# A change to a kernel

A Trainium2 kernel in raw Bass. Each change is traced through the code before it is run; then its result is given, and at the end why.

## The inputs

From the reference program:

~~~python
kernel_name = 'mk_flamingo_gated_d1_seqx_r4_5454b6'
~~~

The reference program's inputs, by name, type and shape:

~~~text
x: float32 [16, 128, 512]
ctx_512: float32 [16, 128, 128]
g_xattn: float32 [1]
g_ffn: float32 [1]
L0_xattn_Wc: float32 [512, 512]
L0_xattn_bc: float32 [512]
L0_ffn_gate_w: float32 [16, 512]
L0_ffn_w1: float32 [16, 128, 512]
L0_ffn_w2: float32 [16, 512, 128]
L0_ffn_w3: float32 [16, 128, 512]
L0_ffn_ws_gate: float32 [512, 512]
L0_ffn_ws_up: float32 [512, 512]
L0_ffn_ws_down: float32 [512, 512]
L0_ffn_shared_gate_w: float32 [1, 512]
~~~

## The kernel

This version passes the check below. Parts that the changes do not touch are left out, as marked.

~~~python
from contextlib import ExitStack
import concourse.bass as bass
from concourse import mybir
F32 = mybir.dt.float32
F32R = mybir.dt.float32r
BF16 = mybir.dt.bfloat16
I32 = mybir.dt.int32
U32 = mybir.dt.uint32
ALU = mybir.AluOpType
ACT = mybir.ActivationFunctionType
AX = mybir.AxisListType
P = 128
B = 16
D = 512
DC = D // P
NG = 4
HG = 4
HD = 32
H = NG * HG
E = 16
I = 128
IS = 512
IC = IS // P
TOPK = 2
NT = B * P * TOPK // P + E - 1
EPS = 1e-5
MACRO = 512
NM = B * P // MACRO
TM = MACRO // P
LAG = 3
RING = 4
FLOOR = 0.5 - 0.5 / P
def need(eng, sem, value):
    if isinstance(value, int) and value <= 0:
        return
    eng.wait_ge(sem, value)
def flamingo_block(nc, x, ctx, g_xattn, g_ffn, wc_t, bc, gate_t, sgate_t, w13_t, w2_t, wsg_t, wsu_t, wsd_t,
# ... lines 38 to 43 left out
    with ExitStack() as stack:
        def sb(name, shape, dt=F32):
            return stack.enter_context(nc.sbuf_tensor(name, shape, dt))
        def sem(name):
            return stack.enter_context(nc.semaphore(name))
        xs = sb("xs", [P, B, D])
        xnT = sb("xnT", [P, DC, B * P])
        experts_at = nc.sbuf_base
# ... lines 52 to 56 left out
        ws_down = sb("ws_down", [P, IC, D])
        shared_at = nc.sbuf_base
        shared = sb("shared", [P, 4 * D])
        gathered_at = nc.sbuf_base
        gathered = sb("gathered", [P, RING, D])
# ... lines 62 to 72 left out
        silu_c = sb("silu_c", [P, 2, I])
        hid = sb("hid", [P, 2, I])
        hidT = sb("hidT", [P, 2, P])
        wc = gathered[:, 0:HG, :]
        wc_high = nc.alloc_sbuf_tensor_at("wc_high", [P, HG, D], F32R, offset=shared_at)
        wc_low = nc.alloc_sbuf_tensor_at("wc_low", [P, HG, D], F32R, offset=experts_at)
        oT_parts = nc.alloc_sbuf_tensor_at("oT_parts", [P, 2, 2, D], F32R, offset=experts_at + HG * D * 4)
        used = [HG * D + 4 * D]
        def own(n, dt=F32):
            a = experts[:, used[0]:used[0] + n]
            used[0] += n
            return a if dt == F32 else a.bitcast(dt)
        qT = own(2 * D).rearrange("p (u n) -> p u n", u=2)
        ctxs = own(2 * P).rearrange("p (u n) -> p u n", u=2)
        ctx_rep = own(D)
        k_diag = own(NG * HG * P)
        v_pad = own(2 * NG * (P + HD)).rearrange("p (u g c) -> p u g c", u=2, g=NG)
        probs = own(H * P)
        probsT = own(NG * D).rearrange("p (g n) -> p g n", g=NG)
        xn = own(2 * D).rearrange("p (u n) -> p u n", u=2)
        xn2 = own(2 * D).rearrange("p (u n) -> p u n", u=2)
        bias_out = own(D)
        neg_max = own(H)
# ... lines 96 to 102 left out
        used[0] = E * DC * 2 * I
# ... lines 104 to 115 left out
        before = own(E * E)
# ... lines 117 to 123 left out
        iota_p = own(P)
        own_p = own(1)
        slot_hot = logitsT.bitcast(BF16).rearrange("p (n s) -> p n s", n=TOPK * B)
        tile_hot = own(TOPK * B * NT).bitcast(BF16).rearrange("p (n w t) -> p n w t", n=TOPK * B, w=2)
        token_f = own(NT)
        passed = own(NT * E)
        expert_f = own(NT)
# ... lines 131 to 139 left out
        bank = [stack.enter_context(nc.psum_tensor(f"bank{i}", [P, 512], F32)) for i in range(8)]
        turn = [bank[4], bank[5]]
        out_bank, wc_bank = bank[6], bank[7]
# ... lines 143 to 145 left out
        shared_loaded = sem("shared_loaded")
        x_loaded = sem("x_loaded")
        ctx_loaded = sem("ctx_loaded")
# ... lines 149 to 156 left out
        st2, mv2, ve2, rs2, xn2s = (sem(n) for n in ("st2", "mv2", "ve2", "rs2", "xn2s"))
        xb_done = sem("xb_done")
        ctx_replicated = sem("ctx_replicated")
        v_padded = sem("v_padded")
        xT_done, qT_saved = sem("xT_done"), sem("qT_saved")
        kT_done, kT_saved = sem("kT_done"), sem("kT_saved")
        scored, maxed, exped, inverted, normed = (sem(n) for n in ("scored", "maxed", "exped", "inverted", "normed"))
        pT_done = sem("pT_done")
        pT_saved = [sem(f"pT_saved{g}") for g in range(NG)]
        pv_done, oT_high, oT_low = sem("pv_done"), sem("oT_high"), sem("oT_low")
        wc_highs, wc_lows = sem("wc_highs"), sem("wc_lows")
        pads_zeroed = sem("pads_zeroed")
        wc_done, x1_done = sem("wc_done"), sem("x1_done")
        x2T_done, x2T_saved = sem("x2T_done"), sem("x2T_saved")
        logits_done, logits_saved, logits_turned = (sem(n) for n in ("logits_done", "logits_saved", "logits_turned"))
# ... lines 172 to 191 left out
                  for n, eng in (("sp", nc.sync), ("pool", nc.gpsimd), ("pe", nc.tensor), ("dve", nc.vector))}
        block = stack.enter_context(nc.Block())
        def apart(eng):
            eng.sem_inc(waited[eng.engine], 1)
        def batch_steps(eng, step):
            for i in range(LAG + 1):
                step(i, i % 2)
            with eng.Fori(0, (B - LAG - 3) // 2) as k:
                for u in range(2):
                    step(k * 2 + (LAG + 1 + u), u)
            for i in range(B - 2, B + LAG):
                step(i, i % 2)
        def has(i, back):
            return 0 <= i - back < B if isinstance(i, int) else True
        def tile_steps(eng, step, last=NT + 2):
            turns = NT // (2 * RING)
            for t in range(RING):
                step(t, t, 0)
            with eng.Fori(0, turns) as k:
                for n in range(2 * RING):
                    step(k * (2 * RING) + (RING + n), n % RING, k * 2 + (1 + n // RING))
            for t in range(RING * (2 * turns + 1), last):
                step(t, t % RING, t // RING)
        def tile_has(t, back):
            return 0 <= t - back < NT if isinstance(t, int) else True
        @block.sync
        def _(sp):
            def load_batch(b, u):
                need(sp, x_loaded, b * 16)
                apart(sp)
                sp.dma_start(xs[:, bass.ds(b, 1), :],
                             x_tiles[bass.ds(b, 1)].rearrange("a p d -> p a d")).then_inc(x_loaded, 16)
                need(sp, ctx_loaded, b * 16)
                apart(sp)
                need(sp, ctx_replicated, b - 1)
                need(sp, v_padded, b - 1)
                apart(sp)
                sp.dma_start(ctxs[:, u:u + 1, :],
                             ctx_tiles[bass.ds(b, 1)].rearrange("a p d -> p a d")).then_inc(ctx_loaded, 16)
            def store_xn2(b, u):
                need(sp, xn2s, b + 1)
                apart(sp)
                need(sp, xn2_stored, b * 16)
                apart(sp)
                sp.dma_start(xn_tiles[bass.ds(b, 1)].rearrange("a p d -> p a d"),
                             xn2[:, u:u + 1, :]).then_inc(xn2_stored, 16)
            def step(i, u):
                if has(i, -2):
                    load_batch(i + 2, u)
                if has(i, 3):
                    store_xn2(i - 3, 1 - u)
            load_batch(0, 0)
            with nc.allow_non_contiguous_dma(reason="the gates"):
                sp.dma_start(tanh_g[:, 0:1], g_xattn.rearrange("(a o) -> a o", a=1).to_broadcast([P, 1])).then_inc(loaded, 16)
                sp.dma_start(tanh_g[:, 1:2], g_ffn.rearrange("(a o) -> a o", a=1).to_broadcast([P, 1])).then_inc(loaded, 16)
                sp.dma_start(bias_out, bc.rearrange("(a o) -> a o", a=1).to_broadcast([P, D])).then_inc(loaded, 16)
                sp.dma_start(gates[:, :, 0:E], gate_t.rearrange("(c p) e -> p c e", p=P)).then_inc(loaded, 16)
                sp.dma_start(gates[:, :, E:E + 1], sgate_t.rearrange("(c p) e -> p c e", p=P)).then_inc(loaded, 16)
            sp.dma_start(wc, wc_t.rearrange("(j p) n -> p j n", p=P)).then_inc(wc_loaded, 16)
            load_batch(1, 1)
            sp.dma_start(ws_gate[:, :, :], wsg_t.rearrange("(c p) n -> p c n", p=P)).then_inc(shared_loaded, 16)
            sp.dma_start(ws_up[:, :, :], wsu_t.rearrange("(c p) n -> p c n", p=P)).then_inc(shared_loaded, 16)
            sp.dma_start(ws_down[:, :, :], wsd_t.rearrange("(c p) n -> p c n", p=P)).then_inc(shared_loaded, 16)
            batch_steps(sp, step)
            sp.wait_ge(logits_turned, 1)
            sp.wait_ge(xn2_stored, 16 * B)
            sp.dma_start(experts[:, 0:E * DC * 2 * I], w13_t).then_inc(w13_loaded, 16)
            sp.wait_ge(experts_done, 1)
            sp.dma_start(experts[:, E * DC * 2 * I:], w2_t).then_inc(w2_loaded, 16)
            def store_y(t, n, r):
                need(sp, y_saved, t + 1)
                apart(sp)
                sp.dma_start(y_slots[bass.ds(t, 1)].rearrange("a p d -> p a d"),
                             y_sb[:, n % 2:n % 2 + 1, :]).then_inc(y_stored[n % 2], 16)
            tile_steps(sp, store_y, NT)
            for b in range(B):
                sp.wait_ge(added2, b + 1)
                sp.wait_ge(x1s_done, b + 1)
                sp.dma_start(out_tiles[b], xs[:, b, :]).then_inc(out_stored, 16)
            sp.wait_ge(out_stored, 16 * B)
        @block.gpsimd
        def _(pool):
# ... lines 274 to 282 left out
            def inverse_root(out_, in_, started, done, b):
                need(pool, started, b + 1)
                pool.tensor_tensor(out_, in_, minus_half[:, :], ALU.pow).then_inc(done, 1)
            def norm(b, g):
                need(pool, inverted, b * NG + g + 1)
                p4 = probs[:, g * D:(g + 1) * D].rearrange("p (j t) -> p j t", j=HG)
                s4 = inv_sum[:, g * HG:(g + 1) * HG].unsqueeze(2).to_broadcast([P, HG, P])
                pool.tensor_tensor(p4, p4, s4, ALU.mult).then_inc(normed, 1)
            def pad_values(b, u):
                need(pool, ctx_loaded, b * 16 + 16)
                need(pool, pv_done, b - 1)
                apart(pool)
                pool.tensor_copy(v_pad[:, u, :, 0:HD],
                                 ctxs[:, u, :].rearrange("p (g d) -> p g d", g=NG)).then_inc(v_padded, 1)
            def add_bias(b):
                need(pool, xn1, b + 1)
                pool.tensor_tensor(xs[:, bass.ds(b, 1), :], xs[:, bass.ds(b, 1), :],
                                   bias_out.unsqueeze(1), ALU.add).then_inc(xb_done, 1)
            inverse_root(rstd1[:, 0:1], var1, ve1, rs1, 0)
            pool.wait_ge(pads_zeroed, 1)
            pad_values(0, 0)
            tri = tri_e.rearrange("p (a b) -> p a b", a=E)
            pool.affine_select(out=tri, in_=tri, compare_op=ALU.is_gt, fill=0.0, base=0,
                               pattern=[[1, E], [-1, E]], channel_multiplier=0).then_inc(consts_p, 1)
# ... lines 307 to 309 left out
            pool.iota(own_p, [[0, 1]], base=0, channel_multiplier=1, allow_small_or_imprecise_dtypes=True).then_inc(consts_p, 1)
            pool.wait_ge(bias_scaled, 1)
            def step(i, u):
                if has(i, 1):
                    for g in range(NG):
                        norm(i - 1, g)
                if has(i, 2):
                    inverse_root(rstd2[:, 0:1], var2, ve2, rs2, i - 2)
                if has(i, -1):
                    inverse_root(rstd1[:, 0:1], var1, ve1, rs1, i + 1)
                if has(i, 0):
                    add_bias(i)
                if has(i, -1):
                    pad_values(i + 1, 1 - u)
            batch_steps(pool, step)
            pool.wait_ge(tokens_done, 1)
            pool.wait_ge(xn2_stored, 16 * B)
            def fetch(t, n, r):
                need(pool, xgT_done, t - RING + 1)
                pool.tensor_copy(tokens_now[:, n:n + 1], slot_token[:, bass.ds(t, 1)]).then_inc(tokens_copied, 1)
                need(pool, tokens_copied, t + 1)
                apart(pool)
                pool.indirect_dma_start(
                    gathered[:, n, :], None, xn_dram,
                    bass.IndirectOffsetOnAxis(ap=tokens_now[:, n:n + 1].bitcast(U32), axis=0)).then_inc(fetched[n], 16)
# ... lines 335 to 346 left out
        def _(pe):
            def four_transposes(dst, src):
                for c in range(4):
                    last = pe.transpose(dst[:, c * P:(c + 1) * P], src[:, c * P:(c + 1) * P], ident[:, :])
                return last
            def x_transpose(i, u):
                need(pe, xn1, i + 1)
                need(pe, pT_saved[3], i - 1)
                if isinstance(i, int) and i == 1:
                    need(pe, qT_saved, 1)
                four_transposes(turn[0], xn[:, u, :]).then_inc(xT_done, 1)
            def k_transpose(i):
                need(pe, ctx_replicated, i + 1)
                need(pe, pT_saved[2], i - 1)
                if isinstance(i, int) and i == 1:
                    need(pe, kT_saved, 1)
                four_transposes(turn[1], ctx_rep).then_inc(kT_done, 1)
            def project(b, u, half):
                if half == 0:
# ... lines 366 to 371 left out
                else:
                    need(pe, oT_low, b + 1)
                    for j in range(HG):
                        mm = pe.matmul(wc_bank[:, :], oT_parts[:, u, 1, j * P:(j + 1) * P], wc_high[:, j, :],
                                       start=False, stop=(j == HG - 1))
                    mm.then_inc(wc_done, 1)
            def x2_transpose(b, i, u):
                need(pe, xn2s, b + 1)
                if has(i, 0):
                    need(pe, qT_saved, i + 1)
                else:
                    need(pe, pT_saved[3], min(i - 1, B))
                    need(pe, x2T_saved, b)
                four_transposes(turn[0], xn2[:, u, :]).then_inc(x2T_done, 1)
            def p_transpose(b, g):
                need(pe, normed, b * NG + g + 1)
                four_transposes(turn[1 - g % 2], probs[:, g * D:(g + 1) * D]).then_inc(pT_done, 1)
            def pv(b, g, u):
                need(pe, pT_saved[g], b + 1)
                if g == 0:
                    need(pe, v_padded, b + 1)
                    need(pe, oT_low, b)
                pad = v_pad[:, u, :, :].rearrange("p g c -> p (g c)")
                mm = pe.matmul(out_bank[:, :], pad[:, g * P:(g + 1) * P], probsT[:, g, :],
                               start=(g == 0), stop=(g == NG - 1))
                if g == NG - 1:
                    mm.then_inc(pv_done, 1)
            def router(b, i):
                need(pe, x2T_saved, b + 1)
                need(pe, exped, NG * (min(i, B) if isinstance(i, int) else i) - 1)
                need(pe, logits_saved, b)
                for c in range(DC):
                    mm = pe.matmul(bank[2][0:E + 1, 0:P], gates[:, c, :], xnT[:, c, bass.ds(b * P, P)],
                                   start=(c == 0), stop=(c == DC - 1))
                mm.then_inc(logits_done, 1)
            def scores(i, u):
                need(pe, qT_saved, i + 1)
                need(pe, kT_saved, i + 1)
                for g in range(NG):
                    need(pe, exped, i * NG + g + 1 - NG)
                    if g == 2:
                        need(pe, logits_saved, i - LAG + 1)
                    pe.matmul(bank[g][:, :], qT[:, u, g * P:(g + 1) * P], k_diag[:, g * D:(g + 1) * D],
                              start=True, stop=True).then_inc(scored, 1)
            def step(i, u):
                v = 1 - u
                if has(i, 0):
                    x_transpose(i, u)
                    k_transpose(i)
                if has(i, 2):
                    if isinstance(i, int) and i == 2:
                        pe.wait_ge(wc_highs, 1)
                        pe.wait_ge(wc_lows, 1)
                    project(i - 2, u, 0)
                if has(i, 3):
                    x2_transpose(i - 3, i, v)
                if has(i, 2):
                    project(i - 2, u, 1)
                if has(i, 1):
                    b = i - 1
                    if has(i, 0):
                        need(pe, kT_saved, i + 1)
                    else:
                        need(pe, pT_saved[2], i - 1)
                    p_transpose(b, 0)
                    if has(i, 3):
                        need(pe, x2T_saved, i - 2)
                    else:
                        need(pe, qT_saved, i + 1)
                    p_transpose(b, 1)
                if has(i, 3):
                    router(i - 3, i)
                if has(i, 1):
                    pv(i - 1, 0, v)
                if has(i, 0):
                    scores(i, u)
                if has(i, 1):
                    p_transpose(b, 2)
                    pv(b, 1, v)
                    p_transpose(b, 3)
                    pv(b, 2, v)
                    pv(b, 3, v)
            pe.wait_ge(consts_p, 2)
            pe.wait_ge(loaded, 16 * 5)
            def shared_gate(m, ic):
                need(pe, silu_s_done, m * IC + ic - 1)
                for c in range(DC):
                    mm = pe.matmul(gate_banks[ic % 2][:, :], ws_gate[:, c, ic * P:(ic + 1) * P],
                                   xnT[:, c, bass.ds(m * MACRO, MACRO)], start=(c == 0), stop=(c == DC - 1))
                mm.then_inc(sg_done, 1)
            def shared_up(m, ic):
                need(pe, hidT_s_done, m * IC + ic - 1)
                for c in range(DC):
                    mm = pe.matmul(up_banks[ic % 2][:, :], ws_up[:, c, ic * P:(ic + 1) * P],
                                   xnT[:, c, bass.ds(m * MACRO, MACRO)], start=(c == 0), stop=(c == DC - 1))
                mm.then_inc(su_done, 1)
            def shared_down(m, ic):
                need(pe, hidT_s_done, m * IC + ic + 1)
                for tt in range(TM):
                    if ic == 0:
                        need(pe, x1s_done, m * TM + tt + 1 - TM)
                    mm = pe.matmul(down_banks[tt][:, :], hidT_s[:, ic, tt * P:(tt + 1) * P], ws_down[:, ic, :],
                                   start=(ic == 0), stop=(ic == IC - 1))
                mm.then_inc(down_s_done, 1)
            def step_then_gate(i, u):
                step(i, u)
                if isinstance(i, int) and i == B + LAG - 2:
                    pe.wait_ge(shared_loaded, 16 * 3)
                    shared_gate(0, 0)
# ... lines 481 to 510 left out
            def expert_of_tile(t):
                return pe.value_load(tile_expert[0:1, bass.ds(t, 1)], min_val=0, max_val=E - 1)
# ... lines 513 to 543 left out
            def tile_then_gate(t, n, r):
                tile_step(t, n, r)
                if isinstance(t, int) and t == NT:
                    shared_gate(1, 0)
# ... lines 548 to 550 left out
            def in_parts(into, left, right, first, last):
                for l, r in ((0, 0), (1, 0), (0, 1)):
                    mm = pe.matmul(into, left(l), right(r), start=(first and (l, r) == (0, 0)), stop=(last and r == 1))
                return mm
            def parts_first(m, ic, w, into, done):
                if isinstance(m, int) and m == 1:
                    need(pe, ws_high, ic * 3 + w + 1)
                    need(pe, ws_low, ic * 3 + w + 1)
                for c in range(DC):
                    if w == 0 and ic == (1 if isinstance(m, int) and m == 1 else 0):
                        need(pe, x_high, m * DC + (c + 1 - DC))
                        need(pe, x_low, m * DC + (c + 1 - DC))
                    mm = in_parts(into, lambda part: ws_parts[:, w, part, c, ic * P:(ic + 1) * P],
                                  lambda part: x_parts[:, part, c, :], c == 0, c == DC - 1)
                mm.then_inc(done, 1)
            def parts_down(m, ic):
                if isinstance(m, int) and m == 1:
                    need(pe, ws_high, ic * 3 + 3)
                    need(pe, ws_low, ic * 3 + 3)
                need(pe, hidT_high, m * IC + (ic + 1 - IC))
                need(pe, hidT_low, m * IC + (ic + 1 - IC))
                for tt in range(TM):
                    if ic == 0:
                        need(pe, x1s_done, m * TM + tt + 1 - TM)
                    mm = in_parts(down_banks[tt][:, :], lambda part: hidT_parts[:, ic % 2, part, tt * P:(tt + 1) * P],
                                  lambda part: ws_parts[:, 2, part, ic, :], ic == 0, ic == IC - 1)
                mm.then_inc(down_s_done, 1)
            def macro_in_parts(m):
                for ic in range(IC):
                    if isinstance(m, int) and m == 1 and ic == 0:
                        continue
                    need(pe, silu_s_done, m * IC + ic - 1)
                    parts_first(m, ic, 0, gate_banks[ic % 2][:, :], sg_done)
                    need(pe, hidT_s_done, m * IC + ic - 1)
                    parts_first(m, ic, 1, up_banks[ic % 2][:, :], su_done)
                    if 0 < ic < IC - 1:
                        parts_down(m, ic - 1)
                parts_down(m, IC - 2)
                parts_down(m, IC - 1)
# ... lines 590 to 593 left out
        def _(act):
            act.wait_ge(loaded, 16 * 5)
            nc.scalar.activation(tanh_g[:, :], tanh_g[:, :], ACT.Tanh).then_inc(gates_tanh, 1)
            act.wait_ge(pads_zeroed, 1)
            def exps(b, g):
                need(act, maxed, b * NG + g + 1)
                need(act, pT_done, b * NG + g + 1 - NG)
                for j in range(HG):
                    h = g * HG + j
                    last = nc.scalar.activation(probs[:, h * P:(h + 1) * P], bank[g][:, j * P:(j + 1) * P], ACT.Exp,
                                                bias=neg_max[:, h:h + 1], accum_out=row_sum[:, h:h + 1])
                last.then_inc(exped, 1)
            def save_kT(i):
                need(act, kT_done, i + 1)
                need(act, scored, i * NG)
                kd = k_diag.rearrange("p (g j t) -> p g j t", g=NG, j=HG)
                ks = turn[1][:, :].rearrange("p (g t) -> p g t", g=NG)
                for j in range(HG):
                    rows = slice(j * HD, (j + 1) * HD)
                    last = nc.scalar.activation(kd[rows, :, j, :], ks[rows], ACT.Copy)
                last.then_inc(kT_saved, 1)
            def save_x2T(b):
                need(act, x2T_done, b + 1)
                nc.scalar.activation(xnT[:, :, bass.ds(b * P, P)], turn[0][:, :].rearrange("p (c n) -> p c n", c=DC),
                                     ACT.Copy).then_inc(x2T_saved, 1)
            def save_pT(b, g):
                need(act, pT_done, b * NG + g + 1)
                need(act, pv_done, b)
                nc.scalar.activation(probsT[:, g, :], turn[1 - g % 2][:, :], ACT.Copy).then_inc(pT_saved[g], 1)
            def step(i, u):
                if has(i, 1):
                    exps(i - 1, 0)
                if has(i, 2):
                    save_pT(i - 2, 2)
                    save_pT(i - 2, 3)
                if has(i, 1):
                    exps(i - 1, 1)
                    exps(i - 1, 2)
                if has(i, 0):
                    save_kT(i)
                if has(i, 3):
                    save_x2T(i - 3)
                if has(i, 1):
                    exps(i - 1, 3)
                    save_pT(i - 1, 1)
            def step_then_high(i, u):
                step(i, u)
                if isinstance(i, int) and i == 0:
                    act.wait_ge(wc_loaded, 16)
                    nc.scalar.activation(wc_high[:, :, :], wc, ACT.Copy).then_inc(wc_highs, 1)
            batch_steps(act, step_then_high)
            def silu_shared(m, ic):
                need(act, sg_done, m * IC + ic + 1)
                need(act, down_s_done, m * IC + ic + 1 - IC)
                nc.scalar.activation(hidT_s[:, ic, :], gate_banks[ic % 2][:, :], ACT.Silu).then_inc(silu_s_done, 1)
            silu_shared(0, 0)
            act.wait_ge(gap_done, 1)
            nc.scalar.activation(gap, gap, ACT.Exp).then_inc(gap_exped, 1)
            for ic in range(1, IC):
                silu_shared(0, ic)
            def tile_step(t, n, r):
                u = n % 2
                if tile_has(t, 0):
                    need(act, xgT_done, t + 1)
                    need(act, up_done, t - 1)
                    nc.scalar.activation(xgT[:, u, :], bank[u][:, :], ACT.Copy).then_inc(xgT_saved, 1)
                    need(act, up_done, t + 1)
                    need(act, hid_done, t - 1)
                    nc.scalar.activation(silu_c[:, u, :], bank[4 + u][:, 0:I], ACT.Silu).then_inc(silu_done, 1)
            tile_steps(act, tile_step)
            def high_of_weights(ic):
                for w, weights in enumerate((ws_gate, ws_up, ws_down)):
                    at = (slice(ic, ic + 1), slice(0, D)) if w == 2 else (slice(0, DC), slice(ic * P, (ic + 1) * P))
                    nc.scalar.activation(ws_parts[:, w, 0, at[0], at[1]], weights[:, at[0], at[1]],
                                         ACT.Copy).then_inc(ws_high, 1)
            def high_of_tokens(m):
                need(act, su_done, m * IC)
                for c in range(DC):
                    nc.scalar.activation(x_parts[:, 0, c, :], xnT[:, c, bass.ds(m * MACRO, MACRO)],
                                         ACT.Copy).then_inc(x_high, 1)
            def macro_in_parts(m, more):
                for ic in range(IC):
                    if isinstance(m, int) and m == 1 and ic < IC - 1:
                        high_of_weights(ic + 1)
                    need(act, sg_done, m * IC + ic + 1)
                    if isinstance(m, int) and m == 1:
                        need(act, down_s_done, IC)
                    else:
                        need(act, hidT_low, m * IC + (ic + 1 - 2 * IC))
                    nc.scalar.activation(hidT_s[:, ic, :], gate_banks[ic % 2][:, :], ACT.Silu).then_inc(silu_s_done, 1)
                    need(act, hidT_s_done, m * IC + ic + 1)
                    need(act, down_s_done, m * IC + ic - 1)
                    nc.scalar.activation(hidT_parts[:, ic % 2, 0, :], hidT_s[:, ic, :], ACT.Copy).then_inc(hidT_high, 1)
                if more:
                    high_of_tokens(m + 1)
            act.wait_ge(up_done, NT)
            high_of_tokens(1)
            high_of_weights(0)
# ... lines 692 to 694 left out
            macro_in_parts(NM - 1, False)
        @block.vector
        def _(dve):
            nc.vector.memset(k_diag, 0.0)
            nc.vector.memset(v_pad, 0.0).then_inc(pads_zeroed, 1)
            def mean_var(x_, stats, mean, var, scale, st, mv, ve, b):
                nc.vector.bn_stats(stats, x_).then_inc(st, 1)
                need(dve, st, b + 1)
                apart(dve)
                nc.vector.bn_aggr(mean, stats).then_inc(mv, 1)
                need(dve, mv, b + 1)
                nc.vector.tensor_scalar(var, mean[:, 1:2], EPS, scale, ALU.add, ALU.mult).then_inc(ve, 1)
            def x_at(b):
                return xs[:, bass.ds(b, 1), :].rearrange("p a d -> p (a d)")
            def stats_x(b):
                need(dve, x_loaded, b * 16 + 16)
                apart(dve)
                mean_var(x_at(b), stats1, mean1, var1, float(HD), st1, mv1, ve1, b)
            def replicate_keys(b, u):
                need(dve, ctx_loaded, b * 16 + 16)
                need(dve, kT_done, b)
                c = ctxs[:, u, :].rearrange("p (g r d) -> p g r d", g=NG, r=1).to_broadcast([P, NG, HG, HD])
                nc.vector.tensor_copy(ctx_rep.rearrange("p (g r d) -> p g r d", g=NG, r=HG), c).then_inc(ctx_replicated, 1)
            def norm_x(b, u):
                need(dve, rs1, b + 1)
                nc.vector.tensor_scalar(xn[:, u, :], x_at(b), mean1[:, 0:1], rstd1[:, 0:1],
                                        ALU.subtract, ALU.mult).then_inc(xn1, 1)
            def max_of(b, g):
                need(dve, scored, b * NG + g + 1)
                nc.vector.tensor_reduce(neg_max[:, g * HG:(g + 1) * HG],
                                        bank[g][:, :].rearrange("p (j t) -> p j t", j=HG), AX.X, ALU.max,
                                        negate=True).then_inc(maxed, 1)
            def invert(b, g):
                need(dve, exped, b * NG + g + 1)
                nc.vector.reciprocal(inv_sum[:, g * HG:(g + 1) * HG],
                                     row_sum[:, g * HG:(g + 1) * HG]).then_inc(inverted, 1)
            def add_attention(b):
                need(dve, wc_done, b + 1)
                need(dve, xb_done, b + 1)
                nc.vector.scalar_tensor_tensor(x_at(b), wc_bank[:, :], tanh_g[:, 0:1], x_at(b),
                                               ALU.mult, ALU.add).then_inc(x1_done, 1)
            def stats_x1(b):
                need(dve, x1_done, b + 1)
                apart(dve)
                mean_var(x_at(b), stats2, mean2, var2, 1.0, st2, mv2, ve2, b)
            def norm_x1(b, u):
                need(dve, rs2, b + 1)
                need(dve, x2T_done, b - 1)
                need(dve, xn2_stored, b * 16 - 16)
                nc.vector.tensor_scalar(xn2[:, u, :], x_at(b), mean2[:, 0:1], rstd2[:, 0:1],
                                        ALU.subtract, ALU.mult).then_inc(xn2s, 1)
            def save_pT(b, g):
                need(dve, pT_done, b * NG + g + 1)
                need(dve, pv_done, b)
                nc.vector.tensor_copy(probsT[:, g, :], turn[1][:, :]).then_inc(pT_saved[g], 1)
            def step(i, u):
                if has(i, 1):
                    max_of(i - 1, 0)
                    max_of(i - 1, 1)
                    invert(i - 1, 0)
                    max_of(i - 1, 2)
                if has(i, 0):
                    norm_x(i, u)
                if has(i, 1):
                    max_of(i - 1, 3)
                if has(i, 0):
                    replicate_keys(i, u)
                if has(i, 2):
                    need(dve, pv_done, i - 1)
                    need(dve, wc_done, i - 3)
                    nc.vector.tensor_copy(oT_parts[:, u, 0, :], out_bank[:, :]).then_inc(oT_high, 1)
                if has(i, 0):
                    need(dve, xT_done, i + 1)
                    nc.vector.tensor_copy(qT[:, u, :], turn[0][:, :]).then_inc(qT_saved, 1)
                if has(i, 2):
                    need(dve, oT_high, i - 1)
                    nc.vector.tensor_tensor(oT_parts[:, u, 1, :], out_bank[:, :],
                                            oT_parts[:, u, 0, :].bitcast(F32), ALU.subtract).then_inc(oT_low, 1)
                if has(i, 1):
                    invert(i - 1, 1)
                if has(i, 3):
                    norm_x1(i - 3, 1 - u)
                if has(i, 1):
                    invert(i - 1, 2)
                if has(i, -1):
                    stats_x(i + 1)
                if has(i, 1):
                    save_pT(i - 1, 0)
                    invert(i - 1, 3)
                if has(i, 3):
                    need(dve, logits_done, i - 2)
                    nc.vector.tensor_copy(logitsT[0:E + 1, bass.ds((i - 3) * P, P)],
                                          bank[2][0:E + 1, 0:P]).then_inc(logits_saved, 1)
                if has(i, 2):
                    add_attention(i - 2)
                    stats_x1(i - 2)
# ... lines 791 to 793 left out
            def step_then_low(i, u):
                step(i, u)
                if isinstance(i, int) and i == 1:
                    dve.wait_ge(wc_highs, 1)
                    nc.vector.tensor_tensor(wc_low[:, :, :], wc, wc_high[:, :, :].bitcast(F32),
                                            ALU.subtract).then_inc(wc_lows, 1)
            batch_steps(dve, step_then_low)
            count = [0]
            def then(ins):
                count[0] += 1
                ins.then_inc(route, 1)
                dve.wait_ge(route, count[0])
# ... lines 806 to 824 left out
            def hidden_shared(m, ic):
                need(dve, silu_s_done, m * IC + ic + 1)
                need(dve, su_done, m * IC + ic + 1)
                nc.vector.tensor_tensor(hidT_s[:, ic, :], up_banks[ic % 2][:, :], hidT_s[:, ic, :],
                                        ALU.mult).then_inc(hidT_s_done, 1)
# ... lines 830 to 880 left out
            def add_shared(m):
                need(dve, down_s_done, m * IC + IC)
                for tt in range(TM):
                    at = m * TM + tt
                    nc.vector.scalar_tensor_tensor(
                        x_at(at), down_banks[tt][:, :], weight[:, 2, bass.ds(at, 1)], x_at(at),
                        ALU.mult, ALU.add).then_inc(x1s_done, 1)
# ... lines 888 to 906 left out
            def low_of_weights(ic):
                for w, weights in enumerate((ws_gate, ws_up, ws_down)):
                    need(dve, ws_high, ic * 3 + w + 1)
                    at = (slice(ic, ic + 1), slice(0, D)) if w == 2 else (slice(0, DC), slice(ic * P, (ic + 1) * P))
                    nc.vector.tensor_tensor(ws_parts[:, w, 1, at[0], at[1]], weights[:, at[0], at[1]],
                                            ws_parts[:, w, 0, at[0], at[1]].bitcast(F32), ALU.subtract).then_inc(ws_low, 1)
            def low_of_tokens(m):
                for c in range(DC):
                    need(dve, x_high, (m - 1) * DC + c + 1)
                    nc.vector.tensor_tensor(x_parts[:, 1, c, :], xnT[:, c, m * MACRO:(m + 1) * MACRO],
                                            x_parts[:, 0, c, :].bitcast(F32), ALU.subtract).then_inc(x_low, 1)
            def tile_then_low(t, n, r):
                tile_step(t, n, r)
                if isinstance(t, int) and t == NT:
                    low_of_tokens(1)
            tile_steps(dve, tile_then_low)
            def add_routed(m, n):
                b = (m - 1) * (B // 2) + n
                need(dve, y_fetched[n], m * (16 * TOPK))
                need(dve, x1s_done, m * TM)
                for k, added in enumerate((added1, added2)):
                    if k:
                        need(dve, added1, b + 1)
                    nc.vector.scalar_tensor_tensor(x_at(b), y_back[:, n, k, :], weight[:, k, bass.ds(b, 1)], x_at(b),
                                                   ALU.mult, ALU.add).then_inc(added, 1)
            def low_of_hidden(m, ic):
                need(dve, hidT_high, (m - 1) * IC + ic + 1)
                need(dve, down_s_done, m * IC + ic - 1)
                nc.vector.tensor_tensor(hidT_parts[:, ic % 2, 1, :], hidT_s[:, ic, :],
                                        hidT_parts[:, ic % 2, 0, :].bitcast(F32), ALU.subtract).then_inc(hidT_low, 1)
# ... lines 937 to 955 left out
def kernel(x, ctx_512, g_xattn, g_ffn, L0_xattn_Wc, L0_xattn_bc, L0_ffn_gate_w, L0_ffn_w1, L0_ffn_w2, L0_ffn_w3,
# ... lines 957 to 960 left out
    def parts(w):
        e, n, h = w.shape
        return np.asarray(w).reshape(e, n, h // P, P).transpose(3, 0, 2, 1)
# ... lines 964 to 979 left out
    ins = {}
    for name in arrays:
        arrays[name] = np.ascontiguousarray(arrays[name])
        ins[name] = nc.dram_tensor(name, arrays[name].shape, mybir.dt.from_np(arrays[name].dtype), kind="ExternalInput").ap()
    xn_dram = nc.dram_tensor("xn_dram", [B * P, D], F32, kind="Internal").ap()
    y_dram = nc.dram_tensor("y_dram", [NT * P, D], F32, kind="Internal").ap()
    out = nc.dram_tensor("out", [B * P, D], F32, kind="ExternalOutput").ap()
# ... lines 987 to 990 left out
~~~

## The check

Each version is built for the chip and then run in the instruction-level simulator with its race detector on. The run must end, and the outputs must be finite and agree with the reference within bounds. A version can fail by a data race, a semaphore race, a deadlock, NaN or inf, wrong values, a read of memory that it has not written, or a refusal by the build. The simulator fills memory that was never written with NaN and refuses most reads of bytes that still belong to an earlier tile. The race detector takes semaphore waits and drains, with what follows from them, as order. Queue order serves between TensorE's matmuls and transposes, except in the row-tile case below; on another engine it does not order a compute instruction's write after an earlier compute instruction's read, whatever the distance. It also counts as data races, when nothing orders them, two engines on one PSUM bank and 32-partition quadrant, reads included; two matmuls from different row tiles of one tiling mode into one bank and quadrant; and two Pool instructions in which different Q7 cores both read or both write the same 16 partitions, the cores being counted from each operand's start partition. A wait on an engine's compute instruction covers its earlier compute instructions. Most reads of SBUF or PSUM bytes last written under another tensor's name are refused, padding included.

## Change 1, to the kernel above

~~~diff
--- before.py
+++ after.py
@@ -73,11 +73,14 @@
         silu_c = sb("silu_c", [P, 2, I])
         hid = sb("hid", [P, 2, I])
         hidT = sb("hidT", [P, 2, P])
-        wc = gathered[:, 0:HG, :]
+        wc = ws_down[:, 0:HG, :]
         wc_high = nc.alloc_sbuf_tensor_at("wc_high", [P, HG, D], F32R, offset=shared_at)
         wc_low = nc.alloc_sbuf_tensor_at("wc_low", [P, HG, D], F32R, offset=experts_at)
         oT_parts = nc.alloc_sbuf_tensor_at("oT_parts", [P, 2, 2, D], F32R, offset=experts_at + HG * D * 4)
-        used = [HG * D + 4 * D]
+        probsT_high = nc.alloc_sbuf_tensor_at("probsT_high", [P, NG, D], F32R, offset=experts_at + 2 * HG * D * 4)
+        probsT_low = nc.alloc_sbuf_tensor_at("probsT_low", [P, NG, D], F32R, offset=gathered_at)
+        v_parts = nc.alloc_sbuf_tensor_at("v_parts", [P, 2, 2, NG * (P + HD)], F32R, offset=experts_at + 3 * HG * D * 4)
+        used = [3 * HG * D + 4 * NG * (P + HD)]
         def own(n, dt=F32):
             a = experts[:, used[0]:used[0] + n]
             used[0] += n
@@ -86,10 +89,7 @@
         ctxs = own(2 * P).rearrange("p (u n) -> p u n", u=2)
         ctx_rep = own(D)
         k_diag = own(NG * HG * P)
-        v_pad = own(2 * NG * (P + HD)).rearrange("p (u g c) -> p u g c", u=2, g=NG)
         probs = own(H * P)
-        probsT = own(NG * D).rearrange("p (g n) -> p g n", g=NG)
-        xn = own(2 * D).rearrange("p (u n) -> p u n", u=2)
         xn2 = own(2 * D).rearrange("p (u n) -> p u n", u=2)
         bias_out = own(D)
         neg_max = own(H)
@@ -124,7 +124,10 @@
         iota_p = own(P)
         own_p = own(1)
         slot_hot = logitsT.bitcast(BF16).rearrange("p (n s) -> p n s", n=TOPK * B)
-        tile_hot = own(TOPK * B * NT).bitcast(BF16).rearrange("p (n w t) -> p n w t", n=TOPK * B, w=2)
+        tile_hot_f32 = own(3 * D)
+        tile_hot = tile_hot_f32[:, 0:TOPK * B * NT].bitcast(BF16).rearrange("p (n w t) -> p n w t", n=TOPK * B, w=2)
+        xn = tile_hot_f32[:, 0:2 * D].rearrange("p (u n) -> p u n", u=2)
+        probsT_full = tile_hot_f32[:, 2 * D:3 * D]
         token_f = own(NT)
         passed = own(NT * E)
         expert_f = own(NT)
@@ -157,15 +160,17 @@
         st2, mv2, ve2, rs2, xn2s = (sem(n) for n in ("st2", "mv2", "ve2", "rs2", "xn2s"))
         xb_done = sem("xb_done")
         ctx_replicated = sem("ctx_replicated")
-        v_padded = sem("v_padded")
+        v_high, v_padded = sem("v_high"), sem("v_padded")
         xT_done, qT_saved = sem("xT_done"), sem("qT_saved")
         kT_done, kT_saved = sem("kT_done"), sem("kT_saved")
         scored, maxed, exped, inverted, normed = (sem(n) for n in ("scored", "maxed", "exped", "inverted", "normed"))
         pT_done = sem("pT_done")
-        pT_saved = [sem(f"pT_saved{g}") for g in range(NG)]
+        pT_high = [sem(f"pT_high{g}") for g in range(NG)]
+        pT_low = [sem(f"pT_low{g}") for g in range(NG)]
+        pT_full = [sem(f"pT_full{g}") for g in range(NG)]
         pv_done, oT_high, oT_low = sem("pv_done"), sem("oT_high"), sem("oT_low")
         wc_highs, wc_lows = sem("wc_highs"), sem("wc_lows")
-        pads_zeroed = sem("pads_zeroed")
+        k_zeroed, pads_zeroed = sem("k_zeroed"), sem("pads_zeroed")
         wc_done, x1_done = sem("wc_done"), sem("x1_done")
         x2T_done, x2T_saved = sem("x2T_done"), sem("x2T_saved")
         logits_done, logits_saved, logits_turned = (sem(n) for n in ("logits_done", "logits_saved", "logits_turned"))
@@ -251,8 +256,12 @@
             load_batch(1, 1)
             sp.dma_start(ws_gate[:, :, :], wsg_t.rearrange("(c p) n -> p c n", p=P)).then_inc(shared_loaded, 16)
             sp.dma_start(ws_up[:, :, :], wsu_t.rearrange("(c p) n -> p c n", p=P)).then_inc(shared_loaded, 16)
-            sp.dma_start(ws_down[:, :, :], wsd_t.rearrange("(c p) n -> p c n", p=P)).then_inc(shared_loaded, 16)
-            batch_steps(sp, step)
+            def step_then_load(i, u):
+                step(i, u)
+                if isinstance(i, int) and i == LAG:
+                    sp.wait_ge(wc_lows, 1)
+                    sp.dma_start(ws_down[:, :, :], wsd_t.rearrange("(c p) n -> p c n", p=P)).then_inc(shared_loaded, 16)
+            batch_steps(sp, step_then_load)
             sp.wait_ge(logits_turned, 1)
             sp.wait_ge(xn2_stored, 16 * B)
             sp.dma_start(experts[:, 0:E * DC * 2 * I], w13_t).then_inc(w13_loaded, 16)
@@ -292,15 +301,29 @@
                 need(pool, ctx_loaded, b * 16 + 16)
                 need(pool, pv_done, b - 1)
                 apart(pool)
-                pool.tensor_copy(v_pad[:, u, :, 0:HD],
-                                 ctxs[:, u, :].rearrange("p (g d) -> p g d", g=NG)).then_inc(v_padded, 1)
+                values = ctxs[:, u, :].rearrange("p (g d) -> p g d", g=NG)
+                padded = v_parts[:, u, :, :].rearrange("p w (g c) -> p w g c", g=NG)[:, :, :, 0:HD]
+                pool.tensor_copy(padded[:, 0], values).then_inc(v_high, 1)
+                need(pool, v_high, b + 1)
+                pool.tensor_tensor(padded[:, 1], values, padded[:, 0].bitcast(F32), ALU.subtract).then_inc(v_padded, 1)
+            def replicate_keys(b, u):
+                need(pool, ctx_loaded, b * 16 + 16)
+                need(pool, kT_done, b)
+                apart(pool)
+                c = ctxs[:, u, :].rearrange("p (g r d) -> p g r d", g=NG, r=1).to_broadcast([P, NG, HG, HD])
+                pool.tensor_copy(ctx_rep.rearrange("p (g r d) -> p g r d", g=NG, r=HG), c).then_inc(ctx_replicated, 1)
+            def low_of_pT(b, g):
+                need(pool, pT_full[g], b + 1)
+                need(pool, pv_done, b)
+                pool.tensor_tensor(probsT_low[:, g, :], probsT_full, probsT_high[:, g, :].bitcast(F32),
+                                   ALU.subtract).then_inc(pT_low[g], 1)
             def add_bias(b):
                 need(pool, xn1, b + 1)
                 pool.tensor_tensor(xs[:, bass.ds(b, 1), :], xs[:, bass.ds(b, 1), :],
                                    bias_out.unsqueeze(1), ALU.add).then_inc(xb_done, 1)
             inverse_root(rstd1[:, 0:1], var1, ve1, rs1, 0)
+            replicate_keys(0, 0)
             pool.wait_ge(pads_zeroed, 1)
-            pad_values(0, 0)
             tri = tri_e.rearrange("p (a b) -> p a b", a=E)
             pool.affine_select(out=tri, in_=tri, compare_op=ALU.is_gt, fill=0.0, base=0,
                                pattern=[[1, E], [-1, E]], channel_multiplier=0).then_inc(consts_p, 1)
@@ -310,17 +333,25 @@
             pool.iota(own_p, [[0, 1]], base=0, channel_multiplier=1, allow_small_or_imprecise_dtypes=True).then_inc(consts_p, 1)
             pool.wait_ge(bias_scaled, 1)
             def step(i, u):
-                if has(i, 1):
-                    for g in range(NG):
-                        norm(i - 1, g)
+                if has(i, 2):
+                    low_of_pT(i - 2, 2)
+                if has(i, 1):
+                    norm(i - 1, 0)
+                if has(i, -1):
+                    replicate_keys(i + 1, 1 - u)
+                if has(i, 1):
+                    norm(i - 1, 1)
+                if has(i, 0):
+                    pad_values(i, u)
+                    add_bias(i)
+                if has(i, 1):
+                    norm(i - 1, 2)
+                    norm(i - 1, 3)
+                    low_of_pT(i - 1, 1)
                 if has(i, 2):
                     inverse_root(rstd2[:, 0:1], var2, ve2, rs2, i - 2)
                 if has(i, -1):
                     inverse_root(rstd1[:, 0:1], var1, ve1, rs1, i + 1)
-                if has(i, 0):
-                    add_bias(i)
-                if has(i, -1):
-                    pad_values(i + 1, 1 - u)
             batch_steps(pool, step)
             pool.wait_ge(tokens_done, 1)
             pool.wait_ge(xn2_stored, 16 * B)
@@ -351,13 +382,13 @@
                 return last
             def x_transpose(i, u):
                 need(pe, xn1, i + 1)
-                need(pe, pT_saved[3], i - 1)
+                need(pe, pT_low[3], i - 1)
                 if isinstance(i, int) and i == 1:
                     need(pe, qT_saved, 1)
                 four_transposes(turn[0], xn[:, u, :]).then_inc(xT_done, 1)
             def k_transpose(i):
                 need(pe, ctx_replicated, i + 1)
-                need(pe, pT_saved[2], i - 1)
+                need(pe, pT_full[2], i - 1)
                 if isinstance(i, int) and i == 1:
                     need(pe, kT_saved, 1)
                 four_transposes(turn[1], ctx_rep).then_inc(kT_done, 1)
@@ -380,20 +411,23 @@
                 if has(i, 0):
                     need(pe, qT_saved, i + 1)
                 else:
-                    need(pe, pT_saved[3], min(i - 1, B))
+                    need(pe, pT_low[3], min(i - 1, B))
                     need(pe, x2T_saved, b)
                 four_transposes(turn[0], xn2[:, u, :]).then_inc(x2T_done, 1)
             def p_transpose(b, g):
                 need(pe, normed, b * NG + g + 1)
                 four_transposes(turn[1 - g % 2], probs[:, g * D:(g + 1) * D]).then_inc(pT_done, 1)
             def pv(b, g, u):
-                need(pe, pT_saved[g], b + 1)
+                need(pe, pT_high[g], b + 1)
                 if g == 0:
                     need(pe, v_padded, b + 1)
                     need(pe, oT_low, b)
-                pad = v_pad[:, u, :, :].rearrange("p g c -> p (g c)")
-                mm = pe.matmul(out_bank[:, :], pad[:, g * P:(g + 1) * P], probsT[:, g, :],
-                               start=(g == 0), stop=(g == NG - 1))
+                columns = slice(g * P, (g + 1) * P)
+                pe.matmul(out_bank[:, :], v_parts[:, u, 0, columns], probsT_high[:, g, :], start=(g == 0), stop=False)
+                pe.matmul(out_bank[:, :], v_parts[:, u, 1, columns], probsT_high[:, g, :], start=False, stop=False)
+                need(pe, pT_low[g], b + 1)
+                mm = pe.matmul(out_bank[:, :], v_parts[:, u, 0, columns], probsT_low[:, g, :],
+                               start=False, stop=(g == NG - 1))
                 if g == NG - 1:
                     mm.then_inc(pv_done, 1)
             def router(b, i):
@@ -404,10 +438,10 @@
                     mm = pe.matmul(bank[2][0:E + 1, 0:P], gates[:, c, :], xnT[:, c, bass.ds(b * P, P)],
                                    start=(c == 0), stop=(c == DC - 1))
                 mm.then_inc(logits_done, 1)
-            def scores(i, u):
+            def scores(i, u, groups):
                 need(pe, qT_saved, i + 1)
                 need(pe, kT_saved, i + 1)
-                for g in range(NG):
+                for g in groups:
                     need(pe, exped, i * NG + g + 1 - NG)
                     if g == 2:
                         need(pe, logits_saved, i - LAG + 1)
@@ -416,8 +450,8 @@
             def step(i, u):
                 v = 1 - u
                 if has(i, 0):
+                    k_transpose(i)
                     x_transpose(i, u)
-                    k_transpose(i)
                 if has(i, 2):
                     if isinstance(i, int) and i == 2:
                         pe.wait_ge(wc_highs, 1)
@@ -432,7 +466,7 @@
                     if has(i, 0):
                         need(pe, kT_saved, i + 1)
                     else:
-                        need(pe, pT_saved[2], i - 1)
+                        need(pe, pT_full[2], i - 1)
                     p_transpose(b, 0)
                     if has(i, 3):
                         need(pe, x2T_saved, i - 2)
@@ -444,11 +478,18 @@
                 if has(i, 1):
                     pv(i - 1, 0, v)
                 if has(i, 0):
-                    scores(i, u)
+                    scores(i, u, (0, 1))
                 if has(i, 1):
                     p_transpose(b, 2)
+                if has(i, 0):
+                    scores(i, u, (2,))
+                if has(i, 1):
+                    need(pe, pT_full[1], b + 1)
+                    p_transpose(b, 3)
+                if has(i, 0):
+                    scores(i, u, (3,))
+                if has(i, 1):
                     pv(b, 1, v)
-                    p_transpose(b, 3)
                     pv(b, 2, v)
                     pv(b, 3, v)
             pe.wait_ge(consts_p, 2)
@@ -594,6 +635,11 @@
         def _(act):
             act.wait_ge(loaded, 16 * 5)
             nc.scalar.activation(tanh_g[:, :], tanh_g[:, :], ACT.Tanh).then_inc(gates_tanh, 1)
+            act.wait_ge(k_zeroed, 1)
+            for u in range(2):
+                last = nc.scalar.activation(v_parts[:, u, :, :], k_diag[:, 0:2 * NG * (P + HD)].rearrange("p (w n) -> p w n", w=2),
+                                            ACT.Copy)
+            last.then_inc(pads_zeroed, 1)
             act.wait_ge(pads_zeroed, 1)
             def exps(b, g):
                 need(act, maxed, b * NG + g + 1)
@@ -619,13 +665,16 @@
             def save_pT(b, g):
                 need(act, pT_done, b * NG + g + 1)
                 need(act, pv_done, b)
-                nc.scalar.activation(probsT[:, g, :], turn[1 - g % 2][:, :], ACT.Copy).then_inc(pT_saved[g], 1)
+                nc.scalar.activation(probsT_high[:, g, :], turn[1 - g % 2][:, :], ACT.Copy).then_inc(pT_high[g], 1)
+                if g in (1, 2):
+                    need(act, pT_low[3 - g], b if g == 1 else b + 1)
+                    nc.scalar.activation(probsT_full, turn[1 - g % 2][:, :], ACT.Copy).then_inc(pT_full[g], 1)
             def step(i, u):
-                if has(i, 1):
-                    exps(i - 1, 0)
                 if has(i, 2):
                     save_pT(i - 2, 2)
                     save_pT(i - 2, 3)
+                if has(i, 1):
+                    exps(i - 1, 0)
                 if has(i, 1):
                     exps(i - 1, 1)
                     exps(i - 1, 2)
@@ -695,8 +744,7 @@
             macro_in_parts(NM - 1, False)
         @block.vector
         def _(dve):
-            nc.vector.memset(k_diag, 0.0)
-            nc.vector.memset(v_pad, 0.0).then_inc(pads_zeroed, 1)
+            nc.vector.memset(k_diag, 0.0).then_inc(k_zeroed, 1)
             def mean_var(x_, stats, mean, var, scale, st, mv, ve, b):
                 nc.vector.bn_stats(stats, x_).then_inc(st, 1)
                 need(dve, st, b + 1)
@@ -710,11 +758,6 @@
                 need(dve, x_loaded, b * 16 + 16)
                 apart(dve)
                 mean_var(x_at(b), stats1, mean1, var1, float(HD), st1, mv1, ve1, b)
-            def replicate_keys(b, u):
-                need(dve, ctx_loaded, b * 16 + 16)
-                need(dve, kT_done, b)
-                c = ctxs[:, u, :].rearrange("p (g r d) -> p g r d", g=NG, r=1).to_broadcast([P, NG, HG, HD])
-                nc.vector.tensor_copy(ctx_rep.rearrange("p (g r d) -> p g r d", g=NG, r=HG), c).then_inc(ctx_replicated, 1)
             def norm_x(b, u):
                 need(dve, rs1, b + 1)
                 nc.vector.tensor_scalar(xn[:, u, :], x_at(b), mean1[:, 0:1], rstd1[:, 0:1],
@@ -746,19 +789,25 @@
             def save_pT(b, g):
                 need(dve, pT_done, b * NG + g + 1)
                 need(dve, pv_done, b)
-                nc.vector.tensor_copy(probsT[:, g, :], turn[1][:, :]).then_inc(pT_saved[g], 1)
+                nc.vector.tensor_copy(probsT_high[:, g, :], turn[1 - g % 2][:, :]).then_inc(pT_high[g], 1)
+            def low_of_pT(b, g):
+                need(dve, pT_high[g], b + 1)
+                need(dve, pv_done, b)
+                nc.vector.tensor_tensor(probsT_low[:, g, :], turn[1 - g % 2][:, :], probsT_high[:, g, :].bitcast(F32),
+                                        ALU.subtract).then_inc(pT_low[g], 1)
             def step(i, u):
                 if has(i, 1):
                     max_of(i - 1, 0)
                     max_of(i - 1, 1)
+                if has(i, 2):
+                    low_of_pT(i - 2, 3)
+                if has(i, 1):
+                    max_of(i - 1, 2)
                     invert(i - 1, 0)
-                    max_of(i - 1, 2)
                 if has(i, 0):
                     norm_x(i, u)
                 if has(i, 1):
                     max_of(i - 1, 3)
-                if has(i, 0):
-                    replicate_keys(i, u)
                 if has(i, 2):
                     need(dve, pv_done, i - 1)
                     need(dve, wc_done, i - 3)
@@ -780,6 +829,7 @@
                     stats_x(i + 1)
                 if has(i, 1):
                     save_pT(i - 1, 0)
+                    low_of_pT(i - 1, 0)
                     invert(i - 1, 3)
                 if has(i, 3):
                     need(dve, logits_done, i - 2)
~~~

### Trace

1. The hunks in order:
- `wc` moves from `gathered` to `ws_down`. `probsT_high`, `probsT_low` and `v_parts` are F32R overlays, and `used` starts at 8704.
- `v_pad`, `probsT` and `xn` leave the first experts region. `tile_hot_f32` (1536 words) holds `tile_hot`, `xn` and `probsT_full`.
- Semaphores: `v_high`, `pT_high/low/full` and `k_zeroed` are new; `pT_saved` is removed.
- SP: the `ws_down` load moves to step 3 behind `wc_lows`.
- Pool: `pad_values` splits into high and low; `replicate_keys` and `low_of_pT` are added; the step is reordered.
- PE: waits renamed, `pv` becomes three matmuls per group, scores split, `k_transpose` goes first.
- ACT: zeroes `v_parts` from `k_diag`; `save_pT` also writes `probsT_full` for g=1,2.
- DVE: loses the `v_pad` memset and `replicate_keys`; gains `low_of_pT` for g=0,3.

2. Overlays, in bytes from `experts_at`: `wc_low` 0-8192, `oT_parts` 8192-16384, `probsT_high` 16384-24576, `v_parts` 24576 + 2·2·640·4 = 34816. `used` is 6144+2560 = 8704 words = 34816 bytes, so they meet exactly. `probsT_low` is 8192 bytes, as large as `gathered`. Through `neg_max` the own sum is 16144 words against 15888 before, and the tail starts at 16384. The remaining small buffers are left out, so that total cannot be formed; 240 words remain for them. The tail grows by 1536-1504 = 32 words, since 32·47 = 1504.

3. `wc` in `ws_down`: can the weight load overwrite it too early? ACT reads `wc` for `wc_high`; DVE waits `wc_highs`, reads `wc`, and increments `wc_lows`. SP waits `sp.wait_ge(wc_lows, 1)` at integer i = 3, which `range(LAG + 1)` reaches once. DVE gives `wc_lows` after its step 1. Both reads and the first DMA are ordered before the new DMA. PE waits `shared_loaded` 48 at i = 17, still three DMAs.

4. Zeroing: DVE memsets `k_diag` (2048 words) and gives `k_zeroed`. ACT copies 1280 words as [P,2,640] into each `v_parts[:, u]`, gives `pads_zeroed` on the second and waits for it. Thus `save_kT` cannot write `k_diag` before those reads end. Pool waits `pads_zeroed` before `pad_values`. Window g is columns 128g to 128g+127 and values lie at 160g to 160g+31, offset 32g inside it, so the matmul places head group g on its 32 rows. Every column read was written under the name `v_parts`.

5. Is `v_parts` reuse ordered? `pad_values(b)` waits `pv_done` b-1, so `pv(b-2)` on the same u has finished, and that waited `v_padded` b-1. The second Pool operation waits `need(pool, v_high, b + 1)` before reading the high part, as the Trainium skill's warning about consecutive Pool instructions requires. PE waits `v_padded`. For `ctxs`, SP waits `ctx_replicated` b-1 and `v_padded` b-1 before loading b: at b=2 both are 1, covering batch 0.

6. Can `ctx_rep` be overwritten early? Pool `replicate_keys(i+1)` waits `kT_done` i+1, meaning `k_transpose(i)` has read it. At i = 0 that transpose needs only `ctx_replicated` 1, given in Pool's prologue. No cycle closes there.

7. PSUM bank 5 (`turn[1]`) in PE step i: `k_transpose(i)` waits `pT_full[2]` i-1, whose ACT copy follows the high copy. `p_transpose(b,0)` waits `kT_saved` i+1. `p_transpose(b,2)` prints only the `normed` wait; can it overwrite g=0 while DVE reads it? `pv(i-1,0)` precedes it on PE and waits both `pT_high[0]` and `pT_low[0]` at b+1, so both DVE reads are done. At i = 16, `pT_full[2]` 15 covers batch 14.

8. Bank 4: `x_transpose(i)` waits `pT_low[3]` i-1; that DVE subtraction itself waits `pT_high[3]`, so ACT and DVE do not read the bank together. `x2_transpose` waits `qT_saved`, `p_transpose(b,1)` waits `x2T_saved` i-2, and `p_transpose(b,3)` waits `need(pe, pT_full[1], b + 1)`. At i = 16, 17, 18 `x2_transpose` waits `pT_low[3]` 15, 16, 16, matching batches 14, 15, 15. The DVE subtraction has one PSUM operand. Pool touches only SBUF, as the Trainium skill's ban on GpSimd in PSUM demands.

9. `probsT_full` is one buffer for two groups. ACT g=1 of batch b waits `pT_low[2]` b, and g=2 waits `pT_low[1]` b+1. For b=5: write g=1 after 5 lows of g=2 (batches 0-4), write g=2 after 6 lows of g=1 (batches 0-5). Each is the last previous reader. Pool reads after `pT_full[g]`, which also covers ACT's earlier high write.

10. `probsT_high` and `probsT_low` reuse: writers all wait `pv_done` b, and `pv` waited the lows, hence the subtractions' reads of the high part. Each pT semaphore has one incrementing engine, in batch order.

11. Deadlock, at middle step i = 8. PE ends step 8 with `pv(7,1)`, `pv(7,2)`, `pv(7,3)`. The first needs Pool's `low_of_pT(7,1)` in step 8, after norms of batch 7; these need `inverted` 32 and hence all exps of batch 7. Scores of batch 7 were issued in PE step 7, so this is met.
`low_of_pT(7,1)` needs ACT's `pT_full[1]` 8, last in ACT step 8, which waits `pT_low[2]` 7: Pool's first action in step 8. Pool's `pad_values(8)` needs `pv_done` 7, from PE step 7.

12. `pv(7,2)` and `pv(7,3)` need ACT, Pool and DVE to enter step 9. Do they need those matmuls first? ACT begins with `save_pT(7,2)` and `(7,3)`, needing `pT_done` 31 and 32 and `pT_low[1]` 8; both transposes precede `pv(7,1)` on PE. Pool finishes step 8 with roots depending on DVE's `stats_x1(6)` and `stats_x(9)`; PE's project of 6 ran earlier in step 8. DVE step 9 runs `max_of(8,0)`, `max_of(8,1)`, then `low_of_pT(7,3)`. All four scores of batch 8 are already issued before `pv(7,1)`. DVE's `oT_high` wait on `pv_done` 8 comes after that low. The order has no cycle.

13. Split scores: group 2 waits `logits_saved` i-2 = 6 at i = 8. DVE stores these logits after `low_of_pT(7,0)` and `invert(7,3)`, neither of which needs `p_transpose(7,3)`. `p_transpose(7,2)` before it needs norm 2 of batch 7, already reachable.

14. First and last trips: at i = 0 Pool needs `ctx_loaded` 32 from `load_batch(1,1)`; `load_batch(2)` needs `v_padded` 1, given in Pool step 0. At i = 17 ACT, Pool and DVE still process batch 15's groups 2 and 3, which PE's step 16 awaits.

15. `xn` double buffer: `norm_x(i)` is issued after DVE waited `xT_done` i in step i-1, covering `x_transpose(i-2)`. `tile_hot` comes after these uses, by DVE's `xT_done` and `pv_done` waits. `gathered` is refilled after `tokens_done`, downstream of logits that PE issued after every `pv`.

16. Numerics and operands: high·high + low·high + high·low gives nearly fp32 accuracy. All `pv` operands are written as F32R. Pool writing F32R is a new pairing; the Trainium skill does not say that it is barred. The left-out half of `project` and the small buffers are not guessed at.

17. No failing order was found. The riskiest new access is the overwrite of bank 5 by `p_transpose(b,2)` after DVE's two reads; it closes through `need(pe, pT_low[g], b + 1)` inside the preceding `pv(b,0)`. The residual risk is the unsummed own region and Pool's F32R output. The forecast is a pass.

Verdict before the run: it passes the check (chance of passing: 80 in 100).

### Result

The version passed the check.

## Why change 1 passed

A near version was refused by the build:

~~~text
ValueError: I-442 (InstTensorTensor): ins[0], tensor 'bank4', is in PSUM, which the Pool engine (nc.gpsimd) cannot read or write, and the compiler refuses it. Issue this instruction on nc.vector or nc.scalar, or give it a tensor in SBUF
  line 341, in _: batch_steps(pool, step)
  line 201, in batch_steps: step(i, i % 2)
  line 332, in step: low_of_pT(i - 1, 1)
  line 307, in low_of_pT: pool.tensor_tensor(probsT_low[:, g, :], turn[1 - g % 2][:, :], probsT_high[:, g, :].bitcast(F32),
~~~

From that version to this one (the hunks that bear on the fault; 13 others are left out):

~~~diff
--- before.py
+++ after.py
@@ -125,7 +125,8 @@
         own_p = own(1)
         slot_hot = logitsT.bitcast(BF16).rearrange("p (n s) -> p n s", n=TOPK * B)
-        tile_hot_f32 = own(TOPK * B * NT)
-        tile_hot = tile_hot_f32.bitcast(BF16).rearrange("p (n w t) -> p n w t", n=TOPK * B, w=2)
+        tile_hot_f32 = own(3 * D)
+        tile_hot = tile_hot_f32[:, 0:TOPK * B * NT].bitcast(BF16).rearrange("p (n w t) -> p n w t", n=TOPK * B, w=2)
         xn = tile_hot_f32[:, 0:2 * D].rearrange("p (u n) -> p u n", u=2)
+        probsT_full = tile_hot_f32[:, 2 * D:3 * D]
         token_f = own(NT)
         passed = own(NT * E)
@@ -167,7 +168,8 @@
         pT_high = [sem(f"pT_high{g}") for g in range(NG)]
         pT_low = [sem(f"pT_low{g}") for g in range(NG)]
+        pT_full = [sem(f"pT_full{g}") for g in range(NG)]
         pv_done, oT_high, oT_low = sem("pv_done"), sem("oT_high"), sem("oT_low")
         wc_highs, wc_lows = sem("wc_highs"), sem("wc_lows")
-        pads_zeroed = sem("pads_zeroed")
+        k_zeroed, pads_zeroed = sem("k_zeroed"), sem("pads_zeroed")
         wc_done, x1_done = sem("wc_done"), sem("x1_done")
         x2T_done, x2T_saved = sem("x2T_done"), sem("x2T_saved")
@@ -302,8 +307,14 @@
                 need(pool, v_high, b + 1)
                 pool.tensor_tensor(padded[:, 1], values, padded[:, 0].bitcast(F32), ALU.subtract).then_inc(v_padded, 1)
+            def replicate_keys(b, u):
+                need(pool, ctx_loaded, b * 16 + 16)
+                need(pool, kT_done, b)
+                apart(pool)
+                c = ctxs[:, u, :].rearrange("p (g r d) -> p g r d", g=NG, r=1).to_broadcast([P, NG, HG, HD])
+                pool.tensor_copy(ctx_rep.rearrange("p (g r d) -> p g r d", g=NG, r=HG), c).then_inc(ctx_replicated, 1)
             def low_of_pT(b, g):
-                need(pool, pT_high[g], b + 1)
+                need(pool, pT_full[g], b + 1)
                 need(pool, pv_done, b)
-                pool.tensor_tensor(probsT_low[:, g, :], turn[1 - g % 2][:, :], probsT_high[:, g, :].bitcast(F32),
+                pool.tensor_tensor(probsT_low[:, g, :], probsT_full, probsT_high[:, g, :].bitcast(F32),
                                    ALU.subtract).then_inc(pT_low[g], 1)
             def add_bias(b):
@@ -375,5 +389,5 @@
             def k_transpose(i):
                 need(pe, ctx_replicated, i + 1)
-                need(pe, pT_low[2], i - 1)
+                need(pe, pT_full[2], i - 1)
                 if isinstance(i, int) and i == 1:
                     need(pe, kT_saved, 1)
@@ -465,9 +479,16 @@
                     pv(i - 1, 0, v)
                 if has(i, 0):
-                    scores(i, u)
+                    scores(i, u, (0, 1))
                 if has(i, 1):
                     p_transpose(b, 2)
+                if has(i, 0):
+                    scores(i, u, (2,))
+                if has(i, 1):
+                    need(pe, pT_full[1], b + 1)
+                    p_transpose(b, 3)
+                if has(i, 0):
+                    scores(i, u, (3,))
+                if has(i, 1):
                     pv(b, 1, v)
-                    p_transpose(b, 3)
                     pv(b, 2, v)
                     pv(b, 3, v)
@@ -641,10 +667,13 @@
                 need(act, pv_done, b)
                 nc.scalar.activation(probsT_high[:, g, :], turn[1 - g % 2][:, :], ACT.Copy).then_inc(pT_high[g], 1)
+                if g in (1, 2):
+                    need(act, pT_low[3 - g], b if g == 1 else b + 1)
+                    nc.scalar.activation(probsT_full, turn[1 - g % 2][:, :], ACT.Copy).then_inc(pT_full[g], 1)
             def step(i, u):
-                if has(i, 1):
-                    exps(i - 1, 0)
                 if has(i, 2):
                     save_pT(i - 2, 2)
                     save_pT(i - 2, 3)
+                if has(i, 1):
+                    exps(i - 1, 0)
                 if has(i, 1):
                     exps(i - 1, 1)
~~~

`low_of_pT` on Pool for groups 1 and 2 is where the change could most easily break: its minuend comes from a transpose in PSUM, which Pool cannot touch. Here its source is `probsT_full`, a slice of SBUF's `tile_hot_f32`. ACT fills it from `turn[1 - g % 2]` and increments `pT_full[g]`; Pool waits `need(pool, pT_full[g], b + 1)`.

The near version passed `turn[1 - g % 2][:, :]` itself to `pool.tensor_tensor`. The build refused I-442 over `bank4`, naming `low_of_pT(i - 1, 1)`; for g=1, `turn[0]` is `bank4`. The message and the PSUM page state the same rule: Pool has no PSUM access.

The one copy buffer serves two groups. `need(act, pT_low[3 - g], b if g == 1 else b + 1)` makes each overwrite wait for the other group's Pool read. For batch 5, g=1 waits for 5 lows of g=2, and g=2 for 6 lows of g=1.

PE may refill the bank once ACT's copy is done: `need(pe, pT_full[1], b + 1)` precedes `p_transpose(b, 3)`. `k_transpose` waits `pT_full[2]`. DVE keeps groups 0 and 3, which it may read from PSUM.

The trace in hindsight. The forecast was right. Step 8 ("Pool touches only SBUF") rules out the near version's fault, and step 9 closes the reuse of `probsT_full`; for batch 5 its counts of 5 and 6 lows recount correctly. Steps 11 to 13 show that the split scores leave no cycle.

One reason in step 5 is false: the warning it cites covers a Pool read of partitions that a different core wrote, whereas here both operations use the same partitions, so each core reads what it wrote itself. The `v_high` wait does order the read as the step says. 

Step 17 ranked bank 5 as the riskiest access; the near version was refused by the build instead, over Pool's PSUM operand. The pass settles two doubts for the checker: the experts region left unsummed in step 2 and Pool's F32R outputs in step 16. Step 15 rests on left-out lines for `tokens_done` and for the uses of `tile_hot`; step 16 names the left-out half of `project`. Behaviour on the chip was not run.

To carry over. When a subtraction moves to Pool, check that every operand is in SBUF; if a copy out of PSUM is added for it, check that the copy waits for the last Pool reader of its buffer and that PE waits for the copy before refilling the bank.
